# A change to a kernel

A Trainium2 kernel in Tile. Each change is traced through the code before it is run; then its result is given, and at the end why.

## The inputs

From the reference program:

~~~python
kernel_name = 'mk_gnn_ffn_d1_gnn_r16_0338d9'
~~~

The reference program's inputs, by name, type and shape:

~~~text
x: float32 [625, 768]
src: int32 [20000]
dst: int32 [20000]
L0_gnn_W1: float32 [768, 1024]
L0_gnn_a_src1: float32 [4, 256]
L0_gnn_a_dst1: float32 [4, 256]
L0_gnn_b1: float32 [1024]
L0_gnn_g1: float32 [1024]
L0_gnn_be1: float32 [1024]
L0_gnn_Wr1: float32 [768, 1024]
L0_gnn_br1: float32 [1024]
L0_gnn_W2: float32 [1024, 768]
L0_gnn_a_src2: float32 [1, 768]
L0_gnn_a_dst2: float32 [1, 768]
L0_gnn_b2: float32 [768]
L0_gnn_g2: float32 [768]
L0_gnn_be2: float32 [768]
L0_gnn_Wr2: float32 [1024, 768]
L0_gnn_br2: float32 [768]
L0_ffn_ln1_g: float32 [768]
L0_ffn_ln1_b: float32 [768]
L0_ffn_ln2_g: float32 [768]
L0_ffn_ln2_b: float32 [768]
L0_ffn_Wq: float32 [12, 768, 64]
L0_ffn_Wk: float32 [12, 768, 64]
L0_ffn_Wv: float32 [12, 768, 64]
L0_ffn_Wp: float32 [768, 768]
L0_ffn_bp: float32 [768]
L0_ffn_Wg: float32 [768, 8]
L0_ffn_W1: float32 [8, 768, 3072]
L0_ffn_b1: float32 [8, 3072]
L0_ffn_W2: float32 [8, 3072, 768]
L0_ffn_b2: float32 [8, 768]
~~~

## The kernel

This version passes the check below. Parts that the changes do not touch are left out, as marked.

~~~python
from contextlib import ExitStack, nullcontext
import concourse.bass as bass
import concourse.tile as tile
from concourse import mybir
from concourse.bass import ds
from concourse.masks import make_identity
from concourse._compat import with_exitstack
F32 = mybir.dt.float32
F16 = mybir.dt.float16
BF16 = mybir.dt.bfloat16
I32 = mybir.dt.int32
U32 = mybir.dt.uint32
AF = mybir.ActivationFunctionType
OP = mybir.AluOpType
AX = mybir.AxisListType
PSUM = bass.MemoryType.PSUM
DRAM = bass.MemoryType.DRAM
N = 625
R = 125
T = N // R
XR = 120
D = 768
KD = D // 128
HC = 1024
KH = HC // 128
HEADS, HID = 4, 256
# ... lines 27 to 37 left out
E, DF = 8, 3072
B = 128
NS = E + N // B
SHUFFLE = (0, 3, 2, 4, 1, 5, 6, 7)
Q = 32
U = B // Q + 1
TA = 3
RE = 640
NR = E * RE + 2 * B
FC = 1024
NFC = DF // FC
NK = DF // 128
BH = E * NK // 2
BLK = FC // 128
NEG = -1.0e30
EPS = 1e-5
ORDER = mybir.DependencyInfo(mybir.DependencyClass.Sync, mybir.DependencyReason.DATA)
def row_bcast(v, n):
    return bass.AP(tensor=v.tensor, offset=v.offset, ap=[[0, B], [1, n]])
@with_exitstack
def gnn_moe_kernel(ctx: ExitStack, tc: tile.TileContext, p, out):
    nc = tc.nc
    const = ctx.enter_context(tc.tile_pool(name="const", bufs=1))
    keep = ctx.enter_context(tc.tile_pool(name="keep", bufs=1))
    small = ctx.enter_context(tc.tile_pool(name="small", bufs=4))
    dram = ctx.enter_context(tc.tile_pool(name="dram", bufs=1, space=DRAM))
    early = ctx.enter_context(ExitStack())
    wp = early.enter_context(tc.tile_pool(name="wp", bufs=4))
    xg = dram.tile([NR, D], F32, name="xg")
    xr = dram.tile([NR, D + 1], F32, name="xr")
# ... lines 68 to 71 left out
    nc.gpsimd.iota(xid.bitcast(I32)[:, :, D:D + 1].rearrange("p t o -> p (t o)"),
# ... lines 73 to 96 left out
    before = const.tile([R, R], BF16, name="before")
# ... lines 98 to 121 left out
    with tc.tile_pool(name="gnn", bufs=1) as gp:
        C = gp.tile([R, T, N], F32, name="C")
# ... lines 124 to 126 left out
        rows = gp.tile([R, HEADS, N], F32, tag="rows", name="rows1")
        al = gp.tile([R, 2, T, HEADS], F32, tag="al", name="al1")
        def load_bc(tag, v, n, eng=nc.gpsimd):
            b = gp.tile([B, D if tag == "bc4" else HC], F32, tag=tag, name=tag)
            eng.dma_start(b[:, :n], row_bcast(v, n))
# ... lines 132 to 140 left out
        def lifted(rows, al, t, h):
            z = gp.tile([R, N], F32, name="z", bufs=4)
            nc.scalar.activation(z, rows[:, h, :], AF.Identity, bias=al[:, 1, t, h:h + 1])
            nc.vector.scalar_tensor_tensor(z, z, 0.2, z, op0=OP.mult, op1=OP.max)
            return z
        with tc.tile_pool(name="oneh", bufs=12) as op_, \
# ... lines 147 to 150 left out
            for i, (n, eng) in enumerate((("dst", nc.sync), ("src", nc.scalar))):
                eng.dma_start(flat.bitcast(I32)[i * G:(i + 1) * G, :GE],
                              p[n].rearrange("(g e) -> g e", e=GE))
            def xload(eng, t):
                eng.dma_start(x[:XR, t, :], p["x"][t * R:t * R + XR, :])
            xload(nc.sync, 0)
            nc.scalar.dma_start(x[XR:], p["x"].rearrange("(t p) d -> p t d", p=R)[XR:])
            w1 = halves("w1", p["L0_gnn_W1"], KD, HC)
# ... lines 159 to 162 left out
            ahead = flat.bitcast(I32)[:G, GE:]
# ... lines 164 to 192 left out
            def target(n, at, weight):
                o = op_.tile([R, n], F16, name=f"oh{n}", bufs=12 if n == R else 2)
                with tc.issue_after(made[0].ins) if made else nullcontext():
# ... lines 196 to 217 left out
            nc.vector.tensor_copy(listed, listed.bitcast(I32))
# ... lines 219 to 227 left out
            nc.tensor.transpose(pt0[:R, :G], flat[:G, 0:1].to_broadcast([G, R]), ident[:G, :G])
# ... lines 229 to 233 left out
            tli = op_.tile([1, G], I32, name="tli", bufs=1)
            nc.vector.tensor_copy(tli, tl[0:1, :])
            drel = etile([G, GJ], "drel")
            nc.vector.scalar_tensor_tensor(drel, tl[:, :, None].to_broadcast([R, G, GJ]), -float(R),
# ... lines 238 to 241 left out
            def overlaps():
# ... lines 243 to 251 left out
                nc.vector.tensor_tensor(selg, iog, cnt[:, :, None].to_broadcast([R, T - 1, G]),
                                        op=OP.is_equal)
                for i, a in enumerate((past, upper, dst)):
                    r = etile([T - 1, GJ], f"rest{i}")
                    for t in range(T - 1):
                        m = op_.tile([R, GJ, G], F32, name="m_", bufs=2)
                        nc.gpsimd.tensor_mul(m, a.rearrange("p g j -> p j g"),
                                             selg[:, t, None, :].to_broadcast([R, GJ, G]))
# ... lines 260 to 264 left out
            oki = op_.tile([1, 1], I32, name="oki", bufs=1)
# ... lines 266 to 280 left out
            def units():
                for t in range(T):
# ... lines 283 to 290 left out
                    for i in range(2):
                        pp = pps.tile([128, 512], F32, tag="p1", name="pp1")
                        for c in range(KD):
                            nc.tensor.matmul(pp[:R, :], yT[:, c, cols(t)], part(w1, KD, c, i, 512),
# ... lines 295 to 306 left out
                    for h in range(HEADS):
                        nc.tensor.transpose(tp[:R, h, :R],
                                            al[:, 0, t, h:h + 1].to_broadcast([R, R]), idr)
                    nc.scalar.copy(rows[:, :, cols(t)], tp[:R, :, :R])
# ... lines 311 to 321 left out
            def norm(t, after):
                with tc.issue_after(after.ins):
# ... lines 324 to 330 left out
            for g in range(G):
                at = nc.values_load(tli[0:1, g:g + 1], engines=[mybir.EngineType.PE], min_val=0,
                                    max_val=T - 1)
                where = cps[:, ds(at, 1), :SH + 1].rearrange("p o n -> p (o n)")
                for j in range(GJ):
                    count(where, j, past[:, g, :], upper[:, g, :], drel[:, g, :])
                if g == 12:
                    with tc.issue_after(made[-1].ins):
                        overlaps()
                if g == 24:
                    with tc.issue_after(made[-1].ins):
# ... lines 342 to 373 left out
            zs = [lifted(rows, al, 0, h) for h in range(HEADS)]
            ok = nc.values_load(oki[0:1, 0:1], min_val=0, max_val=1)
# ... lines 376 to 392 left out
        sx = right.enter_context(tc.tile_pool(name="sx", bufs=1, side="right", reuse_waits="tile"))
        l1g = load_vector(sx.tile([B, D], F32, tag="xa", name="l1g"), p["L0_ffn_ln1_g"])
        l1b = load_vector(sx.tile([B, D + 1], F32, tag="ra", name="l1b")[:, :D], p["L0_ffn_ln1_b"])
        norms = keep.tile([R, T, 4], F32, name="norms")
        with tc.tile_pool(name="gw", bufs=2, reuse_waits="tile") as gw, \
# ... lines 398 to 406 left out
            class Messages:
# ... lines 408 to 414 left out
                def weigh(self, h, rows, al, z=None):
                    z = z if z is not None else lifted(rows, al, self.t, h)
# ... lines 417 to 432 left out
                def gather(self, h, pieces, xl, tag="acc"):
                    if self.agg is None:
# ... lines 435 to 450 left out
            pe_order.enter_context(tc.manual_schedule(engines={mybir.EngineType.PE}))
# ... lines 452 to 458 left out
            for h in range(HEADS):
                msgs[0].weigh(h, rows, al, zs[h])
# ... lines 461 to 466 left out
            def messages(t, between=None):
# ... lines 468 to 470 left out
                for h in range(HEADS):
                    this.turn(h)
                    if then:
                        then.weigh(h, rows, al)
                    if h:
                        this.gather(h - 1, [((h - 1) * HID, (h - 1) * HID, HID)], xl)
                if between is not None:
# ... lines 478 to 518 left out
            b2 = load_bc("bc2", p["L0_gnn_b2"], D)
# ... lines 520 to 533 left out
            rows2 = gp.tile([R, HEADS, N], F32, tag="rows", name="rows2")
            tp = ps.tile([128, 8, 128], F32, tag="p2", name="tpa")
            for t in range(T):
                nc.tensor.transpose(tp[:R, t, :R], al2[:, 0, t, 0:1].to_broadcast([R, R]), idr)
# ... lines 538 to 541 left out
            def finish2(t):
# ... lines 543 to 545 left out
                for i in range(2):
                    c = slice(i * 384, (i + 1) * 384)
                    nc.vector.scalar_tensor_tensor(hw[:, c], m.agg[:R, i * 512:i * 512 + 384],
                                                   inv[:, 0:1], b2[:, c], op0=OP.mult, op1=OP.add)
                norm_affine(hw[:, :D], hw[:, :D], D, g2, be2)
                nc.vector.tensor_add(x[:, t, :], x[:, t, :], hw[:, :D])
            def messages2(t):
# ... lines 553 to 557 left out
                with tc.issue_after(msgs[t].weighed.ins):
# ... lines 559 to 574 left out
    pos = [keep.tile([R, 1], I32, name=f"pos{t}") for t in range(T)]
    nblk = keep.tile([1, 1], I32, name="nblk")
    table = keep.tile([1, 2, NS + 1], I32, name="table")
    first = keep.tile([1, 1], I32, name="first")
    sxt = right.enter_context(tc.tile_pool(name="sxt", bufs=1, side="right", reuse_waits="tile"))
    xaT = sxt.tile([128, KD, B], F32, name="xaT")
    pool, SP, PE = mybir.EngineType.Pool, mybir.EngineType.SP, mybir.EngineType.PE
    rt = ctx.enter_context(ExitStack())
    ap = rt.enter_context(tc.tile_pool(name="rt", bufs=1, side="right", reuse_waits="tile"))
    with tc.tile_pool(name="att", bufs=1, reuse_waits="tile") as a1, \
            tc.tile_pool(name="aw", bufs=3, reuse_waits="tile") as aw, \
            tc.tile_pool(name="aps", bufs=2, space=PSUM, reuse_waits="tile") as ps:
        bp, l2g, l2b = (load_vector(ap.tile([B, D], F32, tag=n, name=n), p["L0_ffn_" + m])
# ... lines 588 to 590 left out
        zt = ap.tile([B, D + 1], F32, tag="zt", name="zt")
        nc.vector.memset(zt[:, :D], 0.0)
        nc.gpsimd.iota(zt.bitcast(I32)[:, D:D + 1], pattern=[[0, 1]], base=N, channel_multiplier=0)
# ... lines 594 to 612 left out
        xx = ap.tile([R, T, D], F32, name="xx")
        hT = ap.tile([128, KD, N], F32, tag="xT", name="hT")
        def normed(t):
            nc.vector.tensor_scalar(xx[:, t, :], x[:, t, :], norms[:, t, 0:1], norms[:, t, 2:3],
                                    op0=OP.subtract, op1=OP.mult)
            nc.vector.tensor_add(xx[:, t, :], xx[:, t, :], bp)
# ... lines 619 to 636 left out
        xa = sx.tile([B, D], F32, tag="xa", name="xa")
        ra = sx.tile([B, D + 1], F32, tag="ra", name="ra")
# ... lines 639 to 658 left out
        sp_order.enter_context(tc.manual_schedule(engines={mybir.EngineType.SP}))
# ... lines 660 to 664 left out
        nb = NR // B
        for buf, w in ((xg, D), (xr, D + 1)):
            v_ = buf.rearrange("(p b) d -> p b d", b=nb)
            for b in range(0, nb, 8):
                n = min(8, nb - b)
                s = nc.sync.dma_start(v_[:, b:b + n, :], zt[:, None, :w].to_broadcast([B, n, w]))
                tc.add_manual_dep(s.ins, v_done.ins.name, ORDER)
# ... lines 672 to 731 left out
            e, at = weights.pop((j, part)), places(part)
            blocks = [(t, h, u) for t in part for h in range(2) for u in range(t + 1)]
            eT = aw.tile([128, len(blocks), R], F32, tag=f"eT{tag}", name="eT", bufs=1)[:R]
            for k in range(0, len(blocks), 4):
                tp = ps.tile([128, 512], F32, tag="p1" if both and k >= 8 else "tp", name="tpe")
                some = blocks[k:k + 4]
                for i, (t, h, u) in enumerate(some):
                    nc.tensor.transpose(tp[:R, i * R:(i + 1) * R],
                                        e[:, h, at[t]][:, cols(u)], idr)
                (nc.scalar.copy if k % 8 else nc.vector.tensor_copy)(
                    eT[:, k:k + len(some), :],
                    tp[:R, :len(some) * R].rearrange("p (u t) -> p u t", t=R))
            for k, b in enumerate(blocks):
                turned[(j,) + b] = eT[:, k, :]
        def mix(j, tiles, tag="p1"):
            for some in tiles:
                o = ps.tile([128, 512], F32, tag=tag, name="o")
                t0 = min(some)
                for t in some:
                    for u in range(t + 1):
                        for h in range(2):
                            c = (2 * j + h) * HS
                            nc.tensor.matmul(o[h * HS:(h + 1) * HS, (t - t0) * R:(t - t0 + 1) * R],
                                             v[:, u, c:c + HS], turned.pop((j, t, h, u)),
                                             start=(u == 0), stop=(u == t))
                (nc.scalar.copy if len(some) > 1 else nc.vector.tensor_copy)(
                    aT[:, j, t0 * R:(t0 + len(some)) * R], o[:, :len(some) * R])
        def tile_turned(src, dst):
            for k in range(0, KD, 3):
                tp = ps.tile([128, 512], F32, tag="tp", name="tp")
                for i in range(3):
                    nc.tensor.transpose(tp[:, i * R:(i + 1) * R],
                                        src[:, (k + i) * 128:(k + i + 1) * 128], idr)
                nc.scalar.copy(dst[:, k:k + 3, :], tp[:, :3 * R].rearrange("p (k t) -> p k t", k=3))
            return dst
        def turn_rows(dst, src, ps, part, copy):
            k0, k1 = ((0, 4), (4, KD))[part]
            tp = ps.tile([128, 512], F32, tag="tp", name="tpx").rearrange("p (k r) -> p k r", k=4)
            for k in range(k0, k1):
                nc.tensor.transpose(tp[:, k - k0, :],
                                    src.rearrange("p (d k) -> p k d", k=KD)[:, k], ident)
            return copy(dst[:, k0:k1, :], tp[:, :k1 - k0, :])
        po, stats = {}, {}
        def project(t, i, cs):
            if cs[0] == 0:
                po[t, i] = ps.tile([128, 512], F32, tag="p1", name="po")
            for c in cs:
                nc.tensor.matmul(po[t, i][:R, :384], aT[:, c, cols(t)], wpj[i][:, c, :],
                                 start=(c == 0), stop=(c == KD - 1))
            if cs[-1] == KD - 1:
                xv = xx[:, t, i * 384:(i + 1) * 384]
                nc.vector.tensor_add(xv, xv, po.pop((t, i))[:R, :384])
                if i == 0:
                    stats[t] = small.tile([R, 2, 6], F32, name="st")
                nc.vector.bn_stats(stats[t][:, i, :], xv)
                if i == 1:
                    mv = small.tile([R, 2], F32, name="mv")
                    nc.vector.bn_aggr(mv, stats[t].rearrange("p a b -> p (a b)"))
                    sd = small.tile([R, 1], F32, name="sd")
                    nc.scalar.activation(sd, mv[:, 1:2], AF.Sqrt, bias=eps[:R])
                    stats[t] = mv, sd
        def second_norm(t):
            mv, sd = stats.pop(t)
            o = h2[:, t, :]
            nc.vector.scalar_tensor_tensor(o, xx[:, t, :], mv[:, 0:1], l2g, op0=OP.subtract,
                                           op1=OP.mult)
            rs = small.tile([R, 1], F32, name="rstd")
            nc.vector.reciprocal(rs, sd)
            nc.vector.scalar_tensor_tensor(o, o, rs, l2b, op0=OP.mult, op1=OP.add)
        h2Ts = {}
        def gate_turn(t):
            h2T = ap.tile([B, D + 1], F32, tag="zt", name="h2T")
            h2T = h2T[:, :KD * R].rearrange("p (k t) -> p k t", k=KD)
            h2Ts[t] = tile_turned(h2[:, t, :], h2T)
        def gate(t):
            h2T = h2Ts.pop(t)
            pl = ps.tile([128, 512], F32, tag="tp", name="pl")
            for c in range(KD):
                nc.tensor.matmul(pl[:R, :E], h2T[:, c, :], wg[:, c, :],
                                 start=(c == 0), stop=(c == KD - 1))
# ... lines 812 to 817 stand in the diff
                       allow_small_or_imprecise_dtypes=True)
        origin = ap.tile([R, 1], F32, name="origin")
        def best(a):
            mx = small.tile([R, 8], F32, name="mx")
            nc.vector.max(mx, a)
            mi = small.tile([R, 8], U32, name="mi")
            nc.vector.max_index(mi, mx, a)
            return mi[:, 0:1]
# ... lines 826 to 831 stand in the diff
            c0 = small.tile([R, E], F32, name="c0")
            nc.vector.tensor_copy(c0, pc[:R, :E])
            nc.vector.tensor_copy(origin, best(c0))
            nc.vector.tensor_copy(first, origin[0:1, :])
        scatters = {}
        def scatter(buf, src, t):
            s = nc.gpsimd.indirect_dma_start(
                out=buf, out_offset=bass.IndirectOffsetOnAxis(ap=pos[t], axis=0),
                in_=src, in_offset=None)
            for q in scatters.setdefault(id(buf), []):
                tc.declare_no_dep(s.ins, q.ins, reason="other rows")
            scatters[id(buf)].append(s)
        def send(t):
            pk = ps.tile([128, 512], F32, tag="tp", name="pk")
            for s in range(t + 1):
                nc.tensor.matmul(pk[:R, :E], before if s == t else ones, oh[:, s, :],
                                 start=(s == 0), stop=(s == t))
            rank = small.tile([R, E], F32, name="rank")
            slot = small.tile([R, 1], F32, name="slot")
            nc.vector.tensor_tensor_reduce(rank, pk[:R, :E], oh[:, t, :], scale=1.0, scalar=0.0,
                                           op0=OP.mult, op1=OP.add, accum_out=slot)
            nc.vector.tensor_scalar_add(slot, slot, float(Q))
# ... lines 854 to 859 stand in the diff
        pe_order.enter_context(tc.manual_schedule(engines={PE}))
        for _ in queries_keys(0):
            pass
        last = H // 2 - 1
        wide, rest = (T - 1, 1), (T - 2, 2, 0)
        whole = ((T - 1,), (1, 3, 2, 0))
        for j in range(last):
            ahead = queries_keys(j + 1)
            done = weigh(j, wide)
            if j == 1:
                with tc.issue_after(done.ins):
                    for t in range(T):
                        normed(t)
            if j:
                mix(j - 1, whole)
            next(ahead)
            next(ahead)
            turn_probs(j, wide, 0, True)
            weigh(j, rest)
            for _ in ahead:
                pass
            turn_probs(j, rest, 1, True)
        most, all_ = range(KD - 1), range(KD)
        early_, late, latest = (2, 1, 0), (3,), (4,)
        weigh(last, early_)
        mix(last - 1, whole)
        project(0, 0, most)
        turn_probs(last, early_, 1)
        project(0, 1, most)
        mix(last, (early_,), "tp")
        pe_order.enter_context(tc.manual_schedule(engines={mybir.EngineType.DVE}))
        divide = weigh(last, late, True)
        for i in range(2):
            project(0, i, (KD - 1,))
        divide(late[0])
        second_norm(0)
        project(1, 0, all_)
        turn_probs(last, late, 0)
        project(1, 1, all_)
        second_norm(1)
        project(2, 0, all_)
        gate_turn(0)
        project(2, 1, all_)
        gate(0)
        second_norm(2)
        choose_first()
        divide = weigh(last, latest, True)
        mix(last, (late,), "tp")
        gate_turn(1)
        send(0)
        gate(1)
        divide(latest[0])
        project(3, 0, range(2))
        gate_turn(2)
        send(1)
        project(3, 0, range(2, 4))
        gate(2)
        project(3, 0, range(4, KD))
        project(3, 1, range(3))
        send(2)
        first_e = nc.values_load(first[0:1, 0:1], engines=[SP, pool], min_val=0, max_val=E - 1)
        nc.gpsimd.dma_start(xa, xg[ds(first_e * RE + Q, B), :])
        project(3, 1, range(3, KD))
        turn_probs(last, latest, 1)
# ... lines 924 to 931 stand in the diff
        gate(3)
        for part in range(2):
            turn_rows(xaT, xa, ps, part, (nc.vector.tensor_copy, nc.scalar.copy)[part])
# ... lines 935 to 961 stand in the diff
    routing = ctx.enter_context(ExitStack())
    ps = routing.enter_context(tc.tile_pool(name="rps", bufs=1, space=PSUM, reuse_waits="tile"))
    piece(ewa, 0, 0)
# ... lines 965 to 972 stand in the diff
    rw = mw.tile([B, D + 1], F32, name="rw", bufs=1)
    iw, iq = (mw.tile([B, 1], I32, name=n, bufs=1) for n in ("iw", "iq"))
    def biases(e):
        bT = mw.tile([128, NK], F32, name="bT")
        of_e = bT_all.rearrange("p (e k) -> p e k", k=NK)[:, ds(e, 1), :]
        return bT, nc.vector.tensor_copy(bT, of_e.rearrange("p o k -> p (o k)"))
    def load_first(e, new):
        with tc.manual_schedule(engines={SP}):
            for c in range(NFC):
# ... lines 982 to 988 stand in the diff
        def __init__(self, M, xT, bT):
            self.M, self.xT, self.bT = M, xT, bT
            self.P = P = B // M
            self.C = 512 if P == 1 else FC // P
            self.n = DF // (self.C * P)
            self.K = self.C // 128
        def block(self, c, g, k):
            return 2 * k + c % 2 if self.P == 1 else g * self.K + k
        def into(self, c):
            M, P, C = self.M, self.P, self.C
            ph = sp.tile([128, 512], F32, name="ph")
            if P == 1:
                w = w1[c // 2].rearrange("p k (j two f) -> p k two j f", two=2, f=128)[:, :, None, c % 2]
            else:
                w = w1[c].rearrange("p k (g j f) -> p k g j f", g=P, f=128)
            for k in range(KD):
                for g in range(P):
                    mm = nc.tensor.matmul(
                        ph[g * M:(g + 1) * M, :C].rearrange("p (j f) -> p j f", f=128),
                        self.xT[:, k, :], w[:, k, g], start=(k == 0), stop=(k == KD - 1))
            self.copied = nc.vector.tensor_copy(hb[c % 2][:, :C], ph[:, :C])
            return mm
        def turn(self, c):
            M = self.M
            tp = sp.tile([128, 4, 128], F32, tag="tp", name="tph")
            for k in range(self.K):
                nc.tensor.transpose(tp[:, k, :], hb[c % 2][:, k * 128:(k + 1) * 128], ident)
            for k in range(self.K):
                for g in range(self.P):
                    f = self.block(c, g, k) + (c // 2 if self.P == 1 else c) * BLK
                    r = slice(g * M, (g + 1) * M)
                    self.made = nc.scalar.activation(hT[c][:, k, r], tp[:, k, r], AF.Relu,
                                                     bias=self.bT[:, f:f + 1])
        def out_of(self, c):
            M, P, K, n = self.M, self.P, self.K, self.n
            w = w2[c // 2 if P == 1 else c]
            order = [(k, i) for k in sorted(range(K), key=lambda k: self.block(c, 0, k) % 2)
                     for i in range(2)]
            for k, i in sorted(order, key=lambda o: o[1]) if c == n - 1 else order:
                for g in range(P):
                    mm = nc.tensor.matmul(
                        pw[i][g * M:(g + 1) * M, :384], hT[c][:, k, g * M:(g + 1) * M],
                        w[:, self.block(c, g, k), i * 384:(i + 1) * 384],
                        start=(c == 0 and k == 0), stop=(c == n - 1 and k == K - 1))
            return mm
        def begin(self):
            self.into(0)
            self.into(1)
            for c in range(2, self.n):
                self.turn(c - 2)
                mm = self.into(c)
            return mm
        def end(self):
            n = self.n
            self.out_of(0)
            self.turn(n - 2)
            self.turn(n - 1)
            for c in range(1, n):
                mm = self.out_of(c)
# ... lines 1048 to 1054 stand in the diff
        w = 384 * min(P, 4) // 4
        for i in range(2):
            for g in range(P):
                for cc in range(4 // P):
                    cs = slice(cc * w, (cc + 1) * w)
                    nc.vector.tensor_add(yv[:, i, cs], yv[:, i, cs], py[i][g * M:(g + 1) * M, cs])
    def scatter_out(rows, idx, M):
        return nc.gpsimd.indirect_dma_start(
            out=out, out_offset=bass.IndirectOffsetOnAxis(ap=idx[:M], axis=0),
            in_=rows[:M, :D], in_offset=None, bounds_check=N - 1, oob_is_err=False)
    def first_step(xT, bT, rows):
        wide = Wide(B, xT, bT)
        with tc.manual_schedule(engines={PE}):
            wide.into(0)
            begun = wide.into(1)
        yield begun
        with tc.manual_schedule(engines={PE}):
            wide.turn(0)
            wide.turn(1)
            yield wide.out_of(0)
        with tc.manual_schedule(engines={PE}):
            wide.into(2)
            wide.into(3)
            wide.turn(2)
            wide.out_of(1)
            for c in range(2, wide.n):
                if c + 2 < wide.n:
                    wide.into(c + 2)
                if c + 1 < wide.n:
                    wide.turn(c + 1)
                wide.out_of(c)
        with tc.issue_after(wide.copied.ins):
            turn_next()
            prepare(rows, iw, B)
        add_up(rows, pw, B)
        scatter_out(rows, iw, B)
        yield wide.made
# ... lines 1092 to 1107 stand in the diff
            nc.tensor.matmul(pc[:1, i * E:(i + 1) * E], ones[:, :1], oh[:, s, :], start=(s == 0),
                             stop=(s == n - 1))
    def row8(name, *shape, tag=None):
        return ap.tile([1, *shape], F32, name=name, tag=tag or name)
    def iota(name, pattern, *shape, base=0):
        a = row8(name, *shape)
        nc.gpsimd.iota(a, pattern=pattern, base=base, channel_multiplier=0,
                       allow_small_or_imprecise_dtypes=True)
        return a
    v = nc.vector
    rank_at = row8("rank_at", E, E)
    for i, r in enumerate(SHUFFLE):
        nc.gpsimd.memset(rank_at[:, i, :], float(r))
    down8 = iota("down8", [[-1, E]], E, base=E - 1)
    is_first = row8("is_first", E)
    v.tensor_scalar(is_first, io8[0:1, :], origin[0:1, :], None, op0=OP.is_equal)
    top = row8("top", E)
    v.scalar_tensor_tensor(top, is_first, float(8 * N), down8, op0=OP.mult, op1=OP.add)
    cnt = row8("cnt", 2, E)
    v.tensor_copy(cnt, pc[:1, :2 * E].rearrange("p (i e) -> p i e", i=2))
    key = row8("key", E)
    v.scalar_tensor_tensor(key, cnt[:, 0, :], 8.0, top, op0=OP.mult, op1=OP.add)
    above = row8("above", E, E)
    v.tensor_tensor(above, key[:, None, :].to_broadcast([1, E, E]),
# ... lines 1132 to 1137 stand in the diff
    v.tensor_scalar(cnt[:, 1, :], cnt[:, 1, :], float(B), None, op0=OP.min)
    v.tensor_mul(cnt[:, 1, :], cnt[:, 1, :], is_first)
    v.tensor_sub(cnt[:, 0, :], cnt[:, 0, :], cnt[:, 1, :])
    for i, a in enumerate((cnt[:, 0, :], numbers, cnt[:, 1, :])):
        m = row8(f"of{i}", E, E, tag="of")
        v.tensor_mul(m, above, a[:, None, :].to_broadcast([1, E, E]))
        v.tensor_reduce(mine[:, i, :], m, AX.X, OP.add)
    left, number, done = (mine[:, i, :] for i in range(3))
    kinds = row8("kinds", 4, E)
    units, size, n_first, odd = (kinds[:, i, :] for i in range(4))
    v.tensor_scalar(units, left, 1.0 / Q, 31.0 / 64, op0=OP.mult, op1=OP.add)
    v.tensor_scalar(units, units, ROUND, -ROUND, op0=OP.add, op1=OP.add)
    v.tensor_scalar(size, units, 0.25, 0.125, op0=OP.mult, op1=OP.add)
    v.tensor_scalar(size, size, ROUND, -ROUND, op0=OP.add, op1=OP.add)
    v.tensor_scalar(odd, units, 1.0, None, op0=OP.min)
    v.tensor_tensor(size, size, odd, op=OP.max)
    v.scalar_tensor_tensor(n_first, size, -4.0, units, op0=OP.mult, op1=OP.add)
    v.tensor_scalar(odd, n_first, 0.5, -0.25, op0=OP.mult, op1=OP.add)
    v.tensor_scalar(odd, odd, ROUND, -ROUND, op0=OP.add, op1=OP.add)
    v.scalar_tensor_tensor(odd, odd, -2.0, n_first, op0=OP.mult, op1=OP.add)
    inc = [size]
    for i in range(3):
        s = 1 << i
        a = row8(f"inc{i}", E)
        v.tensor_copy(a[:, :s], inc[-1][:, :s])
        v.tensor_add(a[:, s:], inc[-1][:, s:], inc[-1][:, :E - s])
        inc.append(a)
    inc = inc[-1]
    base = row8("base", E)
    v.tensor_sub(base, inc, size)
    v.scalar_tensor_tensor(done, number, float(RE), done, op0=OP.mult, op1=OP.add)
    v.tensor_copy(nblk, inc[:, E - 1:E])
    ios = iota("ios", [[1, NS], [0, E]], NS, E)
    ioe = iota("ioe", [[0, NS], [1, E]], NS, E)
    sel = row8("sel", NS, E)
    v.tensor_tensor(sel, inc[:, None, :].to_broadcast([1, NS, E]), ios, op=OP.is_le)
    tabf = row8("tabf", 4, NS + 1)
    v.memset(tabf, 0.0)
    who = row8("who", NS)
    v.tensor_reduce(who, sel, AX.X, OP.add)
    real = row8("real", NS)
    v.tensor_scalar(real, who, float(E), None, op0=OP.is_lt)
    v.tensor_scalar_min(who, who, float(E - 1))
    v.tensor_tensor(sel, ioe, who[:, :, None].to_broadcast([1, NS, E]), op=OP.is_equal)
    its = row8("its", 5, NS)
    for i, a in enumerate((base, n_first, odd, number, done)):
        m = row8(f"its{i}", NS, E, tag="itsof")
        v.tensor_mul(m, sel, a[:, None, :].to_broadcast([1, NS, E]))
        v.tensor_reduce(its[:, i, :], m, AX.X, OP.add)
    begin, n_first, odd, its_number, from_row = (its[:, i, :] for i in range(5))
    loc = row8("loc", 3, NS)
    at, u, w_ = (loc[:, i, :] for i in range(3))
    v.tensor_sub(at, ios[:, :, 0], begin)
# ... lines 1191 to 1197 stand in the diff
    v.tensor_add(u, u, w_)
    v.scalar_tensor_tensor(at, u, float(Q), from_row, op0=OP.mult, op1=OP.add)
    v.tensor_scalar(tabf[:, 3, :NS], at, float(NR - U * Q), None, op0=OP.min)
    a = tabf[:, 0, :]
    v.scalar_tensor_tensor(a[:, :NS], its_number, 2.0, tabf[:, 1, :NS], op0=OP.mult, op1=OP.add)
    w = tabf[:, 2, :NS]
    v.scalar_tensor_tensor(w, a[:, 1:], 8.0, w, op0=OP.mult, op1=OP.add)
    v.scalar_tensor_tensor(w, a[:, :NS], 128.0, w, op0=OP.mult, op1=OP.add)
# ... lines 1206 to 1227 stand in the diff
    sp2 = ctx.enter_context(tc.tile_pool(name="sp2", bufs=1, space=PSUM, reuse_waits="tile"))
    pq = [sp2.tile([128, 512], F32, name=f"pq{i}") for i in range(2)]
    mq = ctx.enter_context(tc.tile_pool(name="mq", bufs=1, reuse_waits="tile"))
    rq = mq.tile([2 * Q, D + 1], F32, name="rq")
    nc.vector.memset(rq[Q:, :], 0.0)
    idle = mq.tile([1, 8], F32, name="idle")
    rs = mq.tile([2 * Q, 2, 384], F32, name="rs")
    hq = mq.tile([128, NK, Q], F32, name="hq")
    def narrow(bT, *then):
        def into(c):
            ph = sp.tile([128, 4, 128], F32, tag="tp", name="phq").rearrange("p a b -> p (a b)")[:, :BLK * Q]
            w = w1[c].rearrange("p k (j g r) -> p k j g r", g=4, r=Q)
            v = ph.rearrange("p (j r) -> p j r", r=Q)
            for k in range(KD):
                for g in range(4):
                    nc.tensor.matmul(v[g * Q:(g + 1) * Q], xT[:, k, :Q], w[:, k, :, g],
                                     start=(k == 0), stop=(k == KD - 1))
            turned = nc.vector.transpose(hq[:, c * BLK:(c + 1) * BLK], v)
            for j in range(c * BLK, (c + 1) * BLK):
                nc.scalar.activation(hq[:, j, :], hq[:, j, :], AF.Relu, bias=bT[:, j:j + 1])
            return turned
        with tc.manual_schedule(engines={PE}):
            for c in range(NFC):
                turned = into(c)
        load_first(*then)
        with tc.manual_schedule(engines={PE}):
            order = [(c, j, i) for c in range(NFC) for j in range(0, BLK, 4) for i in range(2)]
            for c, j, i in sorted(order, key=lambda o: o[0] and 1 + o[2]):
                for g in range(4):
                    nc.tensor.matmul(
                        pq[i][g * Q:(g + 1) * Q, :384], hq[:, c * BLK + j + g, :],
                        w2[c][:, j + g, i * 384:(i + 1) * 384], start=(c == 0 and j == 0),
                        stop=(c == NFC - 1 and j == BLK - 4))
        with tc.issue_after(turned.ins):
            prepare(rq, iq, Q)
        yq = rq[:, :D].rearrange("p (i c) -> p i c", i=2)
        for i in range(2):
# ... lines 1265 to 1273 stand in the diff
    n_blk = nc.values_load(nblk[0:1, 0:1], min_val=1, max_val=NS)
    sp_order.close()
# ... lines 1276 to 1288 stand in the diff
                of[64].begin()
        with c64.Else():
            with tc.If((w & 4) == 4):
                with tc.manual_schedule(engines={PE}):
                    of[B].begin()
        with tc.If((w & 1) == 1) as c32:
            narrow(bT, *then)
        with c32.Else():
            nc.vector.memset(iq, N)
            load_first(*then)
        turn_next()
        def scatter_narrow(*others):
# ... lines 1301 to 1307 stand in the diff
                of[M].end()
# ... lines 1309 to 1315 stand in the diff
        with d64.Else():
            with tc.If((w & 4) == 4) as d128:
                finish(B)
            with d128.Else():
                nc.gpsimd.dma_start(idle, xr[0:1, :8])
                load_second(*then)
                scatter_narrow()
_INS = [
    'x', 'src', 'dst', 'L0_gnn_W1', 'L0_gnn_a_src1', 'L0_gnn_a_dst1', 'L0_gnn_b1', 'L0_gnn_g1',
    'L0_gnn_be1', 'L0_gnn_Wr1', 'L0_gnn_br1', 'L0_gnn_W2', 'L0_gnn_a_src2', 'L0_gnn_a_dst2',
    'L0_gnn_b2', 'L0_gnn_g2', 'L0_gnn_be2', 'L0_gnn_Wr2', 'L0_gnn_br2', 'L0_ffn_ln1_g',
    'L0_ffn_ln1_b', 'L0_ffn_ln2_g', 'L0_ffn_ln2_b', 'L0_ffn_Wq', 'L0_ffn_Wk', 'L0_ffn_Wv',
    'L0_ffn_Wp', 'L0_ffn_bp', 'L0_ffn_Wg', 'L0_ffn_W1', 'L0_ffn_b1', 'L0_ffn_W2', 'L0_ffn_b2',
]
def kernel(**inputs):
    import numpy as _np
    import concourse.bacc as _bacc
    import concourse.tile as _tile
    from concourse import mybir as _mybir
    from concourse.bass_utils import run_bass_kernel_spmd as _run
    nc = _bacc.Bacc("TRN2", target_bir_lowering=False, num_devices=1)
    arrays, args = {}, {}
    for name in _INS:
        a = _np.ascontiguousarray(inputs[name])
        arrays[f"in_{name}_dram"] = a
        args[name] = nc.dram_tensor(f"in_{name}_dram", a.shape, _mybir.dt.from_np(a.dtype),
                                    kind="ExternalInput").ap()
    out = nc.dram_tensor("out_0_dram", (N, D), F32, kind="ExternalOutput").ap()
    with _tile.TileContext(nc) as tc:
        gnn_moe_kernel(tc, args, out)
    r = _run(nc, [arrays], core_ids=[0])
    return r.results[0]["out_0_dram"]
~~~

## The check

Each version is built for the chip and then run in the instruction-level simulator with its race detector on. The run must end, and the outputs must be finite and agree with the reference within bounds. A version can fail by a data race, a semaphore race, a deadlock, NaN or inf, wrong values, a read of memory that it has not written, or a refusal by the build. The simulator fills memory that was never written with NaN and refuses most reads of bytes that still belong to an earlier tile. Tile gives a tile its slot at its first write; tiles of one tag take their slots in the order in which the code first writes them, while other ready work may be reordered; a deadlock over slots is found when the kernel is built.

## Change 1, to the kernel above

~~~diff
--- before.py
+++ after.py
@@ -812,6 +812,7 @@
             nc.vector.tensor_copy(lg[:, t, :], pl[:R, :E])
             choose(t)
         ef = ap.tile([R, T], F32, name="ef")
+        ei = ap.tile([R, T], I32, name="ei")
         oh = ap.tile([R, T, E], BF16, name="oh")
         io8 = ap.tile([R, E], F32, name="io8")
         nc.gpsimd.iota(io8, pattern=[[1, E]], base=0, channel_multiplier=0,
@@ -826,6 +827,7 @@
         def choose(t):
             nc.vector.tensor_copy(ef[:, t:t + 1], best(lg[:, t, :]))
             nc.vector.tensor_scalar(oh[:, t, :], io8, ef[:, t:t + 1], None, op0=OP.is_equal)
+            nc.vector.tensor_copy(ei[:, t:t + 1], ef[:, t:t + 1])
         def choose_first():
             pc = ps.tile([128, 512], F32, tag="tp", name="pc")
             nc.tensor.matmul(pc[:R, :E], ones, oh[:, 0, :], start=True, stop=True)
@@ -854,6 +856,11 @@
             nc.vector.scalar_tensor_tensor(pos[t], ef[:, t:t + 1], float(RE), slot, op0=OP.mult,
                                            op1=OP.add)
             scatter(xg, h2[:, t, :], t)
+        def add_sums(t):
+            nc.vector.tensor_add(x[:, t, :], x[:, t, :], xx[:, t, :])
+            nc.gpsimd.indirect_dma_start(
+                out=xx[:, t, :], out_offset=None, in_=p["L0_ffn_b2"],
+                in_offset=bass.IndirectOffsetOnAxis(ap=ei[:, t:t + 1], axis=0))
         def send_sums(t):
             nc.vector.tensor_add(x[:, t, :], x[:, t, :], xx[:, t, :])
             scatter(xr, xid[:, t, :], t)
@@ -924,8 +931,7 @@
         second_norm(3)
         mix(last, (latest,), "tp")
         for t in range(TA):
-            send_sums(t)
-        nc.gpsimd.dma_start(ra, xr[ds(first_e * RE + Q, B), :])
+            add_sums(t)
         project(4, 0, all_)
         gate_turn(3)
         project(4, 1, all_)
@@ -935,27 +941,21 @@
         second_norm(4)
         pe_order.close()
     early.close()
-    W1, W2, b2 = p["L0_ffn_W1"], p["L0_ffn_W2"], p["L0_ffn_b2"]
+    W1, W2 = p["L0_ffn_W1"], p["L0_ffn_W2"]
     w1, w2 = [None] * NFC, [None] * NFC
     def piece(ew, l, c):
         (w2 if l else w1)[c] = ew.tile([128, FC // 128, D] if l else [128, KD, FC], F32,
                                        name=f"ew{l}_{c}")
     def load_half(to, e, c, k, **cond):
-        nc.sync.dma_start(to, W1[ds(e, 1), :, c * FC:(c + 1) * FC]
-                          .rearrange("o (p k) f -> p (o k) f", p=128)[:, k:k + 3], **cond)
+        return nc.sync.dma_start(to, W1[ds(e, 1), :, c * FC:(c + 1) * FC]
+                                 .rearrange("o (p k) f -> p (o k) f", p=128)[:, k:k + 3], **cond)
     def load_piece(e, l, c, **cond):
         if l:
             of_e = W2[ds(e, 1), c * FC:(c + 1) * FC, :].rearrange(
                 "o (k two p) d -> two p (o k) d", two=2, p=128)
             to = w2[c].rearrange("p (k two) d -> two p k d", two=2)
-            for i in range(2):
-                s = nc.sync.dma_start(to[i], of_e[i], **cond)
-            return s
-        else:
-            for k in range(0, KD, 3):
-                load_half(w1[c][:, k:k + 3, :], e, c, k, **cond)
-    def load_bias(e, **cond):
-        nc.sync.dma_start(b2b, b2[ds(e, 1), :].to_broadcast([B, D]), **cond)
+            return [nc.sync.dma_start(to[i], of_e[i], **cond) for i in range(2)]
+        return [load_half(w1[c][:, k:k + 3, :], e, c, k, **cond) for k in range(0, KD, 3)]
     ewa = ctx.enter_context(tc.tile_pool(name="ewa", bufs=1, reuse_waits="tile"))
     mw = ctx.enter_context(tc.tile_pool(name="mw", bufs=2, reuse_waits="tile"))
     sp = ctx.enter_context(tc.tile_pool(name="sps", bufs=2, space=PSUM, reuse_waits="tile"))
@@ -965,8 +965,6 @@
     piece(ewa, 1, 0)
     load_piece(first_e, 0, 0)
     load_piece(first_e, 1, 0)
-    b2b = mw.tile([B, D], F32, name="b2b", bufs=1)
-    load_bias(first_e)
     hb = [mw.tile([128, 512], F32, name=f"hb{i}", bufs=1) for i in range(2)]
     hT = [mw.tile([128, 4, 128], F32, name=f"hT{c}", bufs=1) for c in range(2 * NFC)]
     pw = [sp.tile([128, 512], F32, name=f"pw{i}", bufs=1) for i in range(2)]
@@ -982,7 +980,6 @@
                 load_piece(e, 0, c, cond=new)
     def load_second(e, new):
         with tc.manual_schedule(engines={SP}):
-            load_bias(e, cond=new)
             for c in range(NFC):
                 load_piece(e, 1, c, cond=new)
     class Wide:
@@ -1048,7 +1045,6 @@
             return mm
     def prepare(rows, idx, M):
         nc.vector.tensor_copy(idx[:M], rows.bitcast(I32)[:M, D:D + 1])
-        nc.vector.tensor_add(rows[:M, :D], rows[:M, :D], b2b[:M])
     def add_up(rows, py, M):
         P = B // M
         yv = rows[:M, :D].rearrange("p (i c) -> p i c", i=2)
@@ -1092,16 +1088,21 @@
     first_a = nc.values_load(first[0:1, 0:1], engines=[mybir.EngineType.DVE], min_val=0, max_val=E - 1)
     bT, _ = biases(first_a)
     step_a = first_step(xaT, bT, ra)
+    for t in range(TA):
+        send_sums(t)
+    nc.gpsimd.dma_start(ra, xr[ds(first_e * RE + Q, B), :])
     begun = next(step_a)
     with tc.issue_after(begun.ins):
         for t in range(TA, T - 1):
             send(t)
-            send_sums(t)
+            add_sums(t)
         gate_turn(T - 1)
         gate(T - 1)
+        for t in range(TA, T - 1):
+            send_sums(t)
     with tc.issue_after(next(step_a).ins):
         send(T - 1)
-        send_sums(T - 1)
+        add_sums(T - 1)
     pc = ps.tile([128, 512], F32, tag="p1", name="cnt")
     for i, n in ((0, T), (1, TA)):
         for s in range(n):
@@ -1132,6 +1133,7 @@
                     key[:, :, None].to_broadcast([1, E, E]), op=OP.is_gt)
     rank = row8("rank", E)
     v.tensor_reduce(rank, above, AX.X, OP.add)
+    send_sums(T - 1)
     v.tensor_tensor(above, rank[:, None, :].to_broadcast([1, E, E]), rank_at, op=OP.is_equal)
     mine = row8("mine8", 3, E)
     numbers = io8[0:1, :]
@@ -1191,7 +1193,7 @@
     v.scalar_tensor_tensor(u, who, 0.0, real, op0=OP.is_gt, op1=OP.mult)
     v.scalar_tensor_tensor(tabf[:, 1, :NS], at, 0.0, u, op0=OP.is_equal, op1=OP.mult)
     v.scalar_tensor_tensor(u, at, 0.0, n_first, op0=OP.is_equal, op1=OP.mult)
-    v.tensor_scalar(tabf[:, 2, :NS], u, 4.0, None, op0=OP.add)
+    v.scalar_tensor_tensor(tabf[:, 2, :NS], u, 4.0, real, op0=OP.add, op1=OP.mult)
     v.scalar_tensor_tensor(u, at, 4.0, n_first, op0=OP.mult, op1=OP.add)
     v.scalar_tensor_tensor(u, at, 0.0, u, op0=OP.is_gt, op1=OP.mult)
     v.scalar_tensor_tensor(w_, at, 0.0, odd, op0=OP.is_equal, op1=OP.mult)
@@ -1206,22 +1208,34 @@
     v.tensor_copy(table, tabf[:, 2:, :])
     rt.close()
     ewb = ctx.enter_context(tc.tile_pool(name="ewb", bufs=1, reuse_waits="tile"))
+    loads = []
     for l, c in ((0, 1), (1, 1), (0, 2), (1, 2)):
         piece(ewb, l, c)
-        first_load = load_piece(first_e, l, c)
+        loads += load_piece(first_e, l, c)
+    first_load = loads[-1]
+    def behind(s, first):
+        tc.add_manual_dep(s.ins, first.ins.name, ORDER)
     free = xid_all.rearrange("p t d -> p (t d)")
     xb = free[:, :U * Q * KD].rearrange("p (b c) -> p b c", b=U)
     xT = free[:, U * Q * KD:2 * U * Q * KD].rearrange("p (k r) -> p k r", k=KD)
-    def rows_in(row, eng=nc.gpsimd, narrow=None, wide=None, whole=None):
+    def rows_in(row, w=None):
         rows = xg[ds(row, U * Q), :].rearrange("(b r) (q c) -> b q r c", r=Q, q=4)
         for b in range(U):
-            c = narrow if b == 0 else wide if b < 3 else whole
-            eng.dma_start(xb[:, b, :], rows[b], **({} if c is None else dict(cond=c)))
+            cond = {} if w is None else dict(cond=unit(w, b))
+            nc.scalar.dma_start(xb[:, b, :], rows[b], **cond)
+    def unit(w, b):
+        return (w >> (b + 1) // 2) & 1
     def turn_next():
         return nc.vector.transpose(xT.rearrange("p j (b r) -> p b j r", r=Q),
                                    xb.rearrange("p b (r j) -> p b j r", r=Q))
-    row_0 = nc.values_load(table[0:1, 1, 0:1], engines=[pool], min_val=0, max_val=NR - U * Q)
-    rows_in(row_0)
+    def word(i, *engines):
+        return nc.values_load(table[0:1, 0, ds(i, 1)], min_val=0, max_val=2047,
+                              **(dict(engines=engines) if engines else {}))
+    def row_of(i, engine):
+        return nc.values_load(table[0:1, 1, ds(i, 1)], engines=[engine], min_val=0,
+                              max_val=NR - U * Q)
+    ACT = mybir.EngineType.Activation
+    rows_in(row_of(0, ACT))
     first_made, = step_a
     right.close()
     routing.close()
@@ -1265,9 +1279,6 @@
             nc.vector.tensor_add(rs[:, i, :], yq[:, i, :], pq[i][:2 * Q, :384])
             nc.vector.tensor_add(rs[:, i, :], rs[:, i, :], pq[i][2 * Q:, :384])
             nc.vector.tensor_add(yq[:Q, i, :], rs[:Q, i, :], rs[Q:, i, :])
-    def word(i, *engines):
-        return nc.values_load(table[0:1, 0, ds(i, 1)], min_val=0, max_val=2047,
-                              **(dict(engines=engines) if engines else {}))
     word_0 = word(0, SP)
     load_first((word_0 >> 8) & 7, (word_0 >> 7) & 1)
     load_second((word_0 >> 8) & 7, (word_0 >> 7) & 1)
@@ -1276,13 +1287,15 @@
     with tc.For_i(0, n_blk, 1, iteration_sync="reg_based") as i:
         w = word(i)
         then = (w >> 4) & 7, (w >> 3) & 1
-        row, row_next = (nc.values_load(table[0:1, 1, ds(k, 1)], engines=[pool], min_val=0,
-                                        max_val=NR - U * Q) for k in (i, i + 1))
-        rows_in(row_next)
-        nc.gpsimd.dma_start(rw, xr[ds(row + Q, B), :])
-        nc.gpsimd.dma_start(rq[:Q], xr[ds(row, Q), :])
+        rows_in(row_of(i + 1, ACT), word(i + 1, ACT))
+        row = row_of(i, pool)
+        for b in (1, 3):
+            s = nc.gpsimd.dma_start(rw[(b - 1) * Q:(b + 1) * Q], xr[ds(row + b * Q, 2 * Q), :],
+                                    cond=unit(w, b))
+            behind(s, loads[b - 1])
+        nc.gpsimd.dma_start(rq[:Q], xr[ds(row, Q), :], cond=unit(w, 0))
         bT, s = biases((w >> 8) & 7)
-        tc.add_manual_dep(s.ins, first_load.ins.name, ORDER)
+        behind(s, first_load)
         of = {M: Wide(M, xT[:, :, Q:Q + M], bT) for M in (64, B)}
         with tc.If((w & 2) == 2) as c64:
             with tc.manual_schedule(engines={PE}):
@@ -1301,7 +1314,7 @@
             s = scatter_out(rq, iq, Q)
             for o in others:
                 tc.declare_no_dep(s.ins, o.ins, reason="other rows")
-            tc.add_manual_dep(s.ins, first_load.ins.name, ORDER)
+            behind(s, first_load)
         def finish(M):
             prepare(rw, iw, M)
             with tc.manual_schedule(engines={PE}):
@@ -1309,7 +1322,7 @@
             load_second(*then)
             add_up(rw, pw, M)
             s = scatter_out(rw, iw, M)
-            tc.add_manual_dep(s.ins, first_made.ins.name, ORDER)
+            behind(s, first_made)
             scatter_narrow(s)
         with tc.If((w & 2) == 2) as d64:
             finish(64)
~~~

### Trace

1. The diff, hunk by hunk.
- `ei` [R, T] I32 is new in pool `ap`; `choose` fills column t from `ef`.
- `add_sums(t)` is new: x += xx, then a gather of `p["L0_ffn_b2"]` rows by `ei` into `xx[:, t, :]`.
- `send_sums(0..2)` and the load of `ra` move behind `gate` and `second_norm`, after `first_step` is created.
- `load_bias`, `b2b` and the add in `prepare` go; `load_half` and `load_piece` return their DMAs.
- `send_sums` for tiles 3 and 4 moves later.
- `tabf[:, 2, :NS]` becomes (u + 4) * real.
- `rows_in` moves to the ACT queue with `cond=unit(w, b)`; `word` moves up; `row_of` is new.
- In the loop, `rw` is loaded in two halves with conditions, and `rq[:Q]` with a condition.
- `behind` replaces the written-out manual dependencies.

2. Does `ei` exist and hold integers before the gather? `choose(t)` runs inside `gate(t)`, and `nc.vector.tensor_copy(ei[:, t:t + 1], ef[:, t:t + 1])` follows the write of `ef`. `add_sums(0..2)` comes after `gate(2)`; `add_sums(3)` after `gate(3)`; `add_sums(T - 1)` after `gate(T - 1)`. The indices are 0 to 7, within E rows, and the gather is issued from GpSimd, where the Trainium skill's DMA page puts indirect transfers. This closes.

3. Is xx free to be overwritten? `second_norm(t)` reads `xx[:, t, :]`. `second_norm(0..3)` stands before the first `add_sums`, and `second_norm(4)` precedes everything after the `pe_order` section. The add in `add_sums` reads xx first; the gather's write to the same tile is ordered behind that by Tile's tracking. `send_sums` then adds b2's row, so x + xx + b2 is what reaches `xr`. The bias is thereby counted once, since `prepare` lost its add. Zero rows of `xr` carry index N and are dropped at the scatter by `bounds_check=N - 1`.

4. Is `ra` loaded with the right tiles? Three calls of `send_sums` precede the DMA in program order, and tile 3's scatter comes after it. The read of `xr` is therefore of tiles 0 to 2, as `xa` was of `xg`. `send_sums(T - 1)` stands before `rt.close()`, so xx is alive. Closed.

5. Do returned lists agree? `load_piece` gives two DMAs in either branch: KD = 6 in steps of 3, or `range(2)`. `loads` gets 8 entries. `behind(s, loads[b - 1])` uses 0 and 2. `first_load` is the last. In the loop, `load_piece` results are ignored. No name `b2` is left in the expert part. Closed.

6. What values can the word's low three bits take? With `units` = ceil(left / 32), `size` is round(units / 4 + 0.125), at least 1 when units > 0, and n_first = units - 4 * size.
- units 1: size 1, n_first -3, word 1.
- units 2: size 1, -2, word 2.
- units 3: size 1, -1, word 3.
- units 4: size 1, 0, word 4.
- units 5: size 1, +1, word 5.
- units 6: size 2, -2, first block 2; the second block has at = 1, so u = 0, word 4.
So a 64-row block has bit 1, a 128-row block has bit 2 and not bit 1. The branches agree: `(w & 2) == 2` picks 64, else `(w & 4) == 4` picks B. Multiplying by `real` only zeroes words past the last block; column NS is zero from the memset. `word(i + 1, ACT)` is in range for NS + 1 columns.

7. Which loads does each word permit? `(w >> (b + 1) // 2) & 1` gives shift 0 for b = 0, shift 1 for b = 1 and 2, shift 2 for b = 3 and 4.
- w = 2: blocks 1 and 2. `Wide(64, xT[:, :, Q:Q + 64])` needs units 1 and 2. Good.
- w = 3: blocks 0, 1, 2. Good.
- w = 4: blocks 3 and 4 only. `xT[:, :, Q:Q + 128]` needs units 1 to 4. Units 1 and 2 are not loaded.
- w = 5: blocks 0, 3, 4. The same gap.
Is the row base shifted so that a 128-row block needs only two units? For w = 4, at = 0, odd = 0, u = 0, so row = from_row and its tokens begin at row + Q, that is unit 1 on. All four units carry tokens. The gap is real.

8. The same for `rw`. b = 1: `rw[0:64]` under bit 1. b = 3: `rw[64:128]` under bit 2. For w = 4, `rw[0:64]` is not loaded, and `finish(B)` runs `prepare(rw, iw, 128)`, which reads `rows.bitcast(I32)[:128, D:D + 1]`, followed by `add_up` over all 128 rows. Does anything else write `rw`? `rw = mw.tile(...)` has no memset, and the only other writer is `add_up` in place. So partitions 0 to 63 are unwritten if no 64-row block came before, and hold the previous 64-row block's finished rows otherwise. In the first case it is a read of unwritten bytes; in the second those rows are added to again and scattered again over their tokens, while 64 real tokens are never written.

9. And `rq[:Q]`? It loads only with bit 0. When w is even, the Else branch does `nc.vector.memset(iq, N)` and `scatter_narrow` still names `rq[:Q, :D]` as its source. `nc.vector.memset(rq[Q:, :], 0.0)` covers partitions 32 to 63 only. If the first block has an even word, partitions 0 to 31 were never written under that name. The indices are all N, so the rows are dropped at the destination; whether the source is still read is not shown. The old code loaded it every trip.

10. xb's unloaded units are at least written: `rows_in(row_of(0, ACT))` has no condition and fills all five, so `turn_next` reads finite data. Stale units give wrong products, not unwritten reads.

11. How likely is w = 4 or 5? It needs an expert with more than 96 rows left, or six or more units. 625 tokens over 8 experts average 78, less at most 128 taken by the first step, so a skewed gate reaches it; the inputs are not shown. The first block belongs to the first-chosen expert's remainder. A remainder of 97 to 160 rows there meets the unwritten `rw` at once; an even first word meets the unwritten `rq`. A 64-row block ahead turns `rw` into stale values instead.

12. Forecast: the bias move closes, but the load conditions leave unwritten the lower half of `rw` for 128-row blocks, and `rq[:Q]` for even words. The read of memory not written is expected first, with wrong values the next likeliest.

Verdict before the run: it reads memory that it has not written, or goes out of bounds (chance of passing: 14 in 100).

### Result

The version read memory that it had not written, or went out of bounds.

~~~text
RuntimeError: Attempt to read data for sbuf tensor rq_7188 (id: 1310) accessed memory that's potentially conflicting with
  - h2_5355 (line 672, id: 1155)
~~~

## Trying a fix

Step 9 found it: for even words `scatter_narrow` reads `rq[:Q, :D]`, whose conditional load was skipped, so `rq_7188` still meets bytes of `h2_5355`. The repair can give those partitions a first write. Steps 7 and 8 name the same slip for units 1 and 2 when w is 4 or 5.

~~~diff
--- before.py
+++ after.py
@@ -1225,5 +1225,5 @@
             nc.scalar.dma_start(xb[:, b, :], rows[b], **cond)
     def unit(w, b):
-        return (w >> (b + 1) // 2) & 1
+        return ((w & 7) + 6) >> 3 if b in (1, 2) else (w >> (b + 1) // 2) & 1
     def turn_next():
         return nc.vector.transpose(xT.rearrange("p j (b r) -> p b j r", r=Q),
@@ -1244,5 +1244,5 @@
     mq = ctx.enter_context(tc.tile_pool(name="mq", bufs=1, reuse_waits="tile"))
     rq = mq.tile([2 * Q, D + 1], F32, name="rq")
-    nc.vector.memset(rq[Q:, :], 0.0)
+    nc.vector.memset(rq, 0.0)
     idle = mq.tile([1, 8], F32, name="idle")
     rs = mq.tile([2 * Q, 2, 384], F32, name="rs")
~~~

One full memset before the loop takes `rq` over from `h2`, and a skipped load leaves finite rows that index N drops. For units 1 and 2 the condition is 0 for low bits 0 and 1, and 1 for 2 to 5, so 128-row blocks load whole in `xb` and `rw`. No space is added. The remaining risks are the lowering of an addition inside a condition and a fault in the moved sums that the first one hid. Chance of passing: 82 in 100.

The patched version passed the check.

The run confirms that the two edits together pass; it does not test the `unit` line alone, and no chip ran it. The memset cures the unwritten read by giving `rq[:Q]` a first write, and the new condition loads the rows that words 4 and 5 need. The memset now covers all 64 partitions. All conditional loads stay. "for even words" is too wide: after an odd word `rq[:Q]` is already written.

## Why change 1 failed

The rule is the checker's, as the check states it: most reads of bytes that still belong to an earlier tile are refused, here even where every row read is then discarded. The starting kernel loaded `rq[:Q]` without a condition on every trip, before any scatter. The reading instruction is not named; the scatter is likely, since `narrow` runs only for odd words, which load `rq`.

The full memset changes no result: iq = N = 625 exceeds `bounds_check=N - 1` with `oob_is_err=False`, so by the code these rows are dropped. Only the checker objects to this read; a chip would discard them.

The trace in hindsight. Step 9 decided it. Its doubt, "whether the source is still read is not shown", is likely settled: it is read.

Step 11's "The first block belongs to the first-chosen expert's remainder" is too wide: left = 0 gives units 0, `odd` 0 and size 0, so another expert's block comes first.

Step 12 set `rw` beside `rq`; the message names `rq` alone. The `rw` and `xb` gap of steps 7 and 8 is real in the code, but no run showed it alone: the failing version's `unit(4, 1)` is (4 >> 1) & 1 = 0. The patched version lacks it: (4 + 6) >> 3 = 1, and words 1, 2, 3, 5 give 0, 1, 1, 1. The gap could give wrong rows on a chip.

To carry over. When a load gains a condition, list every reader that still runs with the condition false, including a scatter whose indices discard all its rows, and check that writes under that tile's name cover the bytes it reads before it runs; the old `nc.vector.memset(rq[Q:, :], 0.0)` wrote `rq`, but not the partitions that the scatter reads. Also tabulate the condition for each code the word can take.
